# A change to a kernel

A Trainium2 kernel in raw Bass. Each change is traced through the code before it is run; then its result is given, and at the end why.

## The inputs

The reference program's inputs, by name, type and shape:

~~~text
x: float32 [6250, 256]
src: int32 [100000]
dst: int32 [100000]
edge_attr_20: float32 [100000, 20]
L0_gnn_Wf1: float32 [20, 256]
L0_gnn_bf1: float32 [256]
L0_gnn_Wf2: float32 [256, 256]
L0_gnn_bf2: float32 [256]
L0_gnn_Wu1: float32 [256, 256]
L0_gnn_bu1: float32 [256]
L0_gnn_Wu2: float32 [256, 256]
L0_gnn_bu2: float32 [256]
L0_gnn_gamma: float32 [256]
L0_gnn_beta: float32 [256]
L0_mix_Wqkv: float32 [256, 768]
L0_mix_Wproj: float32 [256, 256]
L0_mix_bproj: float32 [256]
L0_mix_ln_g: float32 [256]
L0_mix_ln_b: float32 [256]
L0_mix_Wg1: float32 [256, 64]
L0_mix_bg1: float32 [64]
L0_mix_Wg2: float32 [64, 256]
L0_mix_bg2: float32 [256]
L0_ffn_W_fx: float32 [256, 512]
L0_ffn_b_fx: float32 [512]
L0_ffn_W_x: float32 [256, 512]
L0_ffn_b_x: float32 [512]
L0_ffn_W_slice: float32 [64, 64]
L0_ffn_b_slice: float32 [64]
L0_ffn_W_q: float32 [64, 64]
L0_ffn_W_k: float32 [64, 64]
L0_ffn_W_v: float32 [64, 64]
L0_ffn_W_out: float32 [512, 256]
L0_ffn_b_out: float32 [256]
L0_ffn_temperature: float32 [1, 8, 1, 1]
~~~

## The kernel

This version passes the check below. Parts that the changes do not touch are left out, as marked.

~~~python
from contextlib import ExitStack
import concourse.bass as bass
from concourse import mybir
from concourse.alu_op_type import AluOpType as ALU
F32 = mybir.dt.float32
F32R = mybir.dt.float32r
I32 = mybir.dt.int32
I16 = mybir.dt.int16
U8 = mybir.dt.uint8
ACT = mybir.ActivationFunctionType
X = mybir.AxisListType.X
ds = bass.ds
P = 128
NODES, C = 6250, 256
CB = C // P
# ... lines 16 to 26 left out
EPAD = NCH * EC
TRASH = NODES
PAD_SRC = NODES + P
# ... lines 30 to 41 left out
PAIRS = ET // 2
# ... lines 43 to 47 left out
FH, FD, FG = 8, 64, 64
HG = FH * FG
HGB = HG // P
# ... lines 51 to 68 left out
def combine_moments(nc, dve, m, t0, n, step, base):
# ... lines 70 to 72 left out
    nc.vector.tensor_tensor(s, half(1), half(4), ALU.add).then_inc(step, 1)
    nc.vector.tensor_tensor(d, half(1), half(4), ALU.subtract).then_inc(step, 1)
    nc.vector.tensor_tensor(q, half(2), half(5), ALU.add).then_inc(step, 1)
    dve.wait_ge(step, base + 3)
    nc.vector.tensor_scalar(cut(m.mean), s, 0.5, None, ALU.mult).then_inc(step, 1)
    nc.vector.scalar_tensor_tensor(out=d, in0=d, scalar=0.25, in1=d, op0=ALU.mult,
                                   op1=ALU.mult).then_inc(step, 1)
    nc.vector.tensor_scalar(q, q, 1.0 / C, EPS, ALU.mult, ALU.add).then_inc(step, 1)
    dve.wait_ge(step, base + 6)
    nc.vector.tensor_tensor(cut(m.rstd), q, d, ALU.add).then_inc(step, 1)
# ... lines 83 to 87 left out
def row_moments(nc, dve, m, var, t0, n, step, base):
# ... lines 89 to 91 left out
    nc.vector.tensor_tensor(s, half(1), half(4), ALU.add).then_inc(step, 1)
    nc.vector.tensor_tensor(d, half(1), half(4), ALU.subtract).then_inc(step, 1)
    nc.vector.tensor_tensor(q, half(2), half(5), ALU.add).then_inc(step, 1)
    dve.wait_ge(step, base + 3)
    nc.vector.tensor_scalar(cut(m.mean), s, 0.5, None, ALU.mult).then_inc(step, 1)
    nc.vector.scalar_tensor_tensor(out=d, in0=d, scalar=0.25, in1=d, op0=ALU.mult,
                                   op1=ALU.mult).then_inc(step, 1)
    dve.wait_ge(step, base + 5)
    nc.vector.scalar_tensor_tensor(out=cut(var), in0=q, scalar=1.0 / C, in1=d, op0=ALU.mult,
                                   op1=ALU.add).then_inc(step, 1)
    dve.wait_ge(step, base + 6)
    nc.vector.tensor_scalar(cut(m.rstd), cut(var), EPS, None, ALU.add).then_inc(step, 1)
def opening(nc, sem, sb, g):
# ... lines 105 to 165 left out
    mat, r2_step = sem("a_mat"), sem("a_r2_step")
# ... lines 167 to 177 left out
    with nc.Block() as block:
        @block.sync
        def _(sp):
            def clear(k, n):
                flat = g.sums_dram[k].rearrange("(p r) c -> p (r c)", p=P)
                width = g.zeros.shape[1]
                sp.dma_start(flat[:, n * width:(n + 1) * width], g.zeros).then_inc(g.table_clear[k], 16)
            def load_x(k, t0, n):
                sp.dma_start(x[:, t0:t0 + n, :], split_rows(g.x_dram, t0, n)).then_inc(x_in[k], 16)
            load_x(0, 0, GT)
            sp.dma_start(wf1_raw[:], g.w["gnn_Wf1"]).then_inc(wf1_in, 16)
            sp.dma_start(src_i, g.src_cols).then_inc(cols_in, 16)
            sp.dma_start(g.dst_all[:], g.dst_cols).then_inc(cols_in, 16)
            for k in (1, 2):
                load_x(k, X_PARTS[k] * GT, (X_PARTS[k + 1] - X_PARTS[k]) * GT)
            load_x(3, X_PARTS[3] * GT, NT - 1 - X_PARTS[3] * GT)
            sp.wait_ge(cleared, CLEAR_TAIL)
            sp.dma_start(x[0:TAIL, NT - 1, :], g.x_dram[(NT - 1) * P:NODES, :]).then_inc(x_in[3], 16)
            sp.wait_ge(filled, FILL_ZEROS)
            pieces = [(k, n) for n in range(CLEARS) for k in range(TABLES)]
            for k in range(NG):
                sp.wait_ge(high_ready, k + 1)
                sp.wait_ge(low_ready, k + 1)
                sp.dma_start(
                    g.xhl_dram[2 * k * GC:2 * (k + 1) * GC, :].rearrange("(t p k) c -> p t (k c)", p=P, k=2),
                    halves[k % 2][:].rearrange("p t k c -> p t (k c)").bitcast(F32)).then_inc(halves_out[k % 2], 16)
                for t, n in pieces[len(pieces) * k // NG:len(pieces) * (k + 1) // NG]:
                    clear(t, n)
            sp.wait_ge(wf1_ready, 4)
            for h in range(2):
                for rows, part in ((ATTR_HIGH[h][0], wf1_high), (ATTR_HIGH[h][1], wf1_low), (ATTR_LOW[h], wf1_high)):
                    sp.dma_start(g.wf1_parts[rows:rows + EF, h, :].bitcast(F32), part[:].bitcast(F32)).then_inc(wf1_out, 16)
            sp.wait_ge(wf1_out, 96)
            sp.wait_ge(r2_step, 5)
            sp.dma_start(g.r2_dram.rearrange("(t p) -> t p", p=P), r2_rows[:]).then_inc(rows_out, 16)
            for k in range(2):
                sp.wait_ge(halves_out[k], 16 * len(range(NG)[k::2]))
            sp.wait_ge(rows_out, 32)
        @block.gpsimd
        def _(pool):
            G = nc.gpsimd
            G.memset(g.zeros, 0.0).then_inc(filled, 1)
            G.memset(g.ident[:], 0.0).then_inc(filled, 1)
            G.memset(earlier[:], 1.0).then_inc(filled, 1)
            pool.wait_ge(filled, FILL_SQUARES)
            G.affine_select(out=g.ident[:], in_=g.ident[:], compare_op=ALU.not_equal, fill=1.0,
                            base=0, pattern=[[-1, P]], channel_multiplier=1).then_inc(filled, 1)
            G.affine_select(out=earlier[:], in_=earlier[:], compare_op=ALU.is_gt, fill=0.0,
                            base=0, pattern=[[-1, P]], channel_multiplier=1).then_inc(filled, 1)
            G.iota(trash_i[:], pattern=[[0, 1]], base=TRASH, channel_multiplier=1).then_inc(filled, 1)
            G.iota(g.first_w[:].bitcast(I32), pattern=[[0, 1]], base=FIRST_EXP << 23,
                   channel_multiplier=-(1 << 23)).then_inc(filled, 1)
            pool.wait_ge(ids_in, 32)
            G.tensor_copy(src16, ids[0]).then_inc(filled, 1)
            for k in range(NG):
                pool.wait_ge(high_ready, k + 1)
                G.tensor_tensor(halves[k % 2][:, :, 1, :], x[:, rows_in(k), :],
                                halves[k % 2][:, :, 0, :].bitcast(F32), ALU.subtract).then_inc(low_ready, 1)
        @block.tensor
        def _(pe):
            T = nc.tensor
# ... lines 239 to 280 left out
            for k in range(NG):
# ... lines 282 to 287 left out
                if k == 0:
                    for b in range(CB):
                        mm = T.matmul(side[0:GH, 0:1], g.wg1[:, b, :], g.ln_b[:, b:b + 1], start=b == 0, stop=b == CB - 1)
                    mm.then_inc(mat, 1)
# ... lines 292 to 297 left out
            T.transpose(side[0:NT, 0:P], var2[:], g.ident[:]).then_inc(mat, 1)
# ... lines 299 to 302 left out
            mm.then_inc(mat, 1)
# ... lines 304 to 308 left out
            mm.then_inc(mat, 1)
# ... lines 310 to 314 left out
            mm.then_inc(mat, 1)
        @block.scalar
        def _(act):
            A = nc.scalar
            for k, rows in enumerate((g.src_rows, g.dst_rows)):
                act.dma_start(ids[k], rows).then_inc(ids_in, 16)
            with nc.allow_non_contiguous_dma(reason="bias columns: a few hundred elements"):
                for t, src in g.weights:
                    act.dma_start(t[:], src).then_inc(weights_in, 16)
# ... lines 324 to 329 left out
            def root(k):
                act.wait_ge(step, MOMENT_STEPS * (k + 1))
                here = m.rstd[:, rows_in(k)]
                A.activation(here, here, ACT.Sqrt).then_inc(std_ready, 1)
            def copy_xT(k):
                for n in range(4):
                    act.wait_ge(turned, 4 * k + n + 1)
                    tiles = pair_tiles(n)
                    A.activation(
                        g.xT[:, :, ds(k * GC + n * 2 * P, len(tiles) * P)].rearrange("p f (t n) -> p f t n", n=P),
                        turn[n % 2][:, 0:len(tiles) * C].rearrange("p (t f n) -> p f t n", f=CB, n=P),
                        ACT.Copy).then_inc(xT_ready, 1)
            def high_half(k):
                if k >= 2:
                    act.wait_ge(halves_out[k % 2], 16 * (k // 2))
                A.activation(halves[k % 2][:, :, 0, :], x[:, rows_in(k), :], ACT.Copy).then_inc(high_ready, 1)
            def expo(k):
# ... lines 347 to 349 left out
                if k:
                    A.activation(fade[k % 2][:], fade_log[:], ACT.Exp).then_inc(faded, 1)
# ... lines 352 to 378 left out
            A.activation(var2[:], var2[:], ACT.Sqrt).then_inc(spread_ab, 1)
        @block.vector
        def _(dve):
# ... lines 382 to 390 left out
            def normalise(k):
# ... lines 392 to 395 left out
                for t in range(k * GT, (k + 1) * GT):
                    V.tensor_scalar(x[:, t, :], x[:, t, :], m.mean[:, t:t + 1], m.rstd[:, t:t + 1],
                                    ALU.subtract, ALU.mult).then_inc(xn_ready, 1)
# ... lines 399 to 424 left out
            def add_group(k):
                dve.wait_ge(k_exp, 4 * k + 4)
                V.tensor_tensor(k_both[:], k_part[k % 2][:, :, 0], k_part[k % 2][:, :, 1], ALU.add).then_inc(sum_step, 1)
# ... lines 428 to 434 left out
                V.tensor_tensor(k_tot[:], k_tot[:], fade[k % 2][:], ALU.mult).then_inc(sum_step, 1)
# ... lines 436 to 441 left out
                V.tensor_tensor(k_tot[:], k_tot[:], k_both[:], ALU.add).then_inc(sum_step, 1)
# ... lines 443 to 460 left out
            V.tensor_scalar(extremes[:, 0, :], extremes[:, 0, :], float(NPAD - HALF), None, ALU.min).then_inc(win_step, 1)
            dve.wait_ge(win_step, 3)
            V.tensor_tensor(extremes[:, 1, :], extremes[:, 1, :], extremes[:, 0, :], ALU.subtract).then_inc(win_step, 1)
            V.tensor_tensor(offset.rearrange("c (t e) -> c t e", e=PC), dst_in,
                            extremes[:, 0, :].unsqueeze(2).to_broadcast([NCH, PAIRS, PC]), ALU.subtract).then_inc(offset_step, 1)
# ... lines 466 to 471 left out
            V.tensor_reduce(g.half_f[:], earlier[:].rearrange("p (e k) -> p e k", k=2)[:, :, 1], X,
                            ALU.add).then_inc(cols_ready, 1)
            V.tensor_copy(trash_f[:], trash_i[:]).then_inc(cols_ready, 1)
            V.tensor_scalar(g.first_limit[:], g.first_w[:], 2.5, None, ALU.mult).then_inc(cols_ready, 1)
            row_stats(0)
            dve.wait_ge(cols_ready, 4)
            V.tensor_scalar(g.to_trash[:], g.src_f[:], trash_f[:, 0:1], -1.0, ALU.subtract, ALU.mult).then_inc(cols_ready, 1)
# ... lines 479 to 484 left out
            for k in range(NG):
# ... lines 486 to 491 left out
                if k == 1:
                    dve.wait_ge(weights_in, ALL_WEIGHTS)
                    dve.wait_ge(mat, 1)
                    V.tensor_tensor(g.bg1f[:], side[0:GH, 0:1], g.bg1[:], ALU.add).then_inc(fold, 1)
# ... lines 496 to 515 left out
            V.tensor_tensor(var2[:], var[:], m.rstd[:], ALU.mult).then_inc(r2_step, 1)
            dve.wait_ge(r2_step, 1)
            V.tensor_tensor(var2[:], var2[:], m.rstd[:], ALU.mult).then_inc(r2_step, 1)
# ... lines 519 to 521 left out
            V.tensor_scalar(var2[:], var2[:], EPS, None, ALU.add).then_inc(r2_step, 1)
# ... lines 523 to 525 left out
            dve.wait_ge(mat, 2)
# ... lines 527 to 529 left out
            dve.wait_ge(mat, 3)
            V.tensor_copy(gram[:].rearrange("p b n -> p (b n)"), g.ps[0][:]).then_inc(stage, 1)
            dve.wait_ge(cleared, CLEAR_HEADS)
            dve.wait_ge(mat, 4)
            dve.wait_ge(stage, 2)
            for f in range(CB):
                V.scalar_tensor_tensor(out=ctx_m[:, f, :], in0=g.ps[1][:, ds(f * P, P)], scalar=k_inv[:, f:f + 1],
                                       in1=head_mask[:], op0=ALU.mult, op1=ALU.mult).then_inc(stage, 1)
            dve.wait_ge(mat, 5)
# ... lines 539 to 593 left out
def messages_and_attention(nc, sem, sb, g):
# ... lines 595 to 622 left out
    late_in = [sem(f"e_late_in{j}") for j in range(PAIRS)]
# ... lines 624 to 660 left out
    with nc.Block() as block:
        @block.sync
        def _(sp):
# ... lines 664 to 724 left out
        def _(pool):
            def gather(c, j):
# ... lines 727 to 733 left out
                for t in range(2):
                    n = ET * c + 2 * j + t
                    nc.gpsimd.indirect_dma_start(
                        gathered[:, j, t, :], None, g.xhl_dram,
                        bass.IndirectOffsetOnAxis(ap=g.dst_all[:, n:n + 1], axis=0), element_offset=C,
                        compute_op=ALU.add).then_inc(late_in[j], 16)
            def scatter(c, j):
                pool.wait_ge(out_ready, PAIRS * c + j + 1)
                pool.wait_ge(sum_ready, PAIRS * c + j + 1)
                for t in range(2 * j, 2 * j + 2):
# ... lines 744 to 749 left out
                    nc.gpsimd.indirect_dma_start(
                        g.sums_dram[k], bass.IndirectOffsetOnAxis(ap=out_idx[:, ET * c + t:ET * c + t + 1], axis=0),
                        summed[c % 2][:, t, 0:C], None, compute_op=ALU.add).then_inc(added[k], 16)
# ... lines 753 to 762 left out
            with pool.Else():
                for j in range(PAIRS):
                    pool.sem_inc(late_in[j], 32 * NCH)
# ... lines 766 to 771 left out
        def _(pe):
            T = nc.tensor
# ... lines 774 to 872 left out
        def _(act):
            A = nc.scalar
            def silu(c, h, f):
# ... lines 876 to 878 left out
                A.activation(hidT[:, h, f, :], hps[:], ACT.Silu, bias=g.bf1[:, f:f + 1]).then_inc(hid_ready, 1)
            def copy_sums(c, p, j):
# ... lines 881 to 885 left out
                A.activation(summed[p][:, ds(2 * j, 2), :], sps[:, :, 0:XW], ACT.Copy).then_inc(sum_ready, 1)
            def high_attr(i, p):
# ... lines 888 to 891 left out
                A.activation(attr_parts[:, p, :], attr[:, p, :], ACT.Copy).then_inc(attr_rounded, 1)
            def high_half(c, j):
                act.wait_ge(msg_ready, PAIRS * c + j + 1)
                A.activation(msg_high[:, j % 2, :, 0:C], msg[:, j % 2, :, :], ACT.Copy).then_inc(high_ready, 1)
            def copy_rows(c, j):
# ... lines 897 to 899 left out
                A.activation(gathered[:, j, :, :], gps[:].rearrange("p (t c) -> p t c", c=C),
                             ACT.Copy).then_inc(gath_copied, 1)
# ... lines 902 to 920 left out
            def output(s, place):
                if place - 2 in AT_HIDDEN:
# ... lines 923 to 925 left out
                    A.activation(cols, cols, ACT.Gelu, bias=g.bg1f[:, 0:1]).then_inc(hid_done, 1)
                if place - 1 in AT_GATE:
# ... lines 928 to 933 left out
                    A.activation(gate[:, f, ds(h * HC, HC)], bankK[:, 0:HC], ACT.Tanh, scale=0.5,
                                 bias=g.bg2h[:, f:f + 1]).then_inc(k_free, 1)
# ... lines 936 to 942 left out
        def _(dve):
# ... lines 944 to 948 left out
            def indicate(i, p, j):
# ... lines 950 to 954 left out
                V.tensor_tensor(spread[:, j % 2, :], id_row[:, p, ds(2 * EC + j * PC, PC)],
                                g.half_f[:].to_broadcast([P, PC]), ALU.is_equal).then_inc(spread_ready, 1)
# ... lines 957 to 969 left out
            def out_rows(c, p, j):
                dve.wait_ge(sum_ready, PAIRS * c + j + 1)
                here = ds(c * ET + 2 * j, 2)
                V.scalar_tensor_tensor(out=redirect[:, j % 2, :], in0=summed[p][:, ds(2 * j, 2), C], scalar=g.first_limit[:, 0:1],
                                       in1=g.to_trash[:, here], op0=ALU.is_gt, op1=ALU.mult).then_inc(redirected, 1)
                dve.wait_ge(redirected, PAIRS * c + j + 1)
                V.tensor_tensor(out_idx[:, here], redirect[:, j % 2, :], g.src_f[:, here], ALU.add).then_inc(out_ready, 1)
            def message(c, j):
                dve.wait_ge(gath_copied, PAIRS * c + j + 1)
                dve.wait_ge(late_in[j], 32 * (c + 1))
# ... lines 980 to 982 left out
                V.tensor_tensor(msg[:, j % 2, :, :], fps[j % 2][:].rearrange("p (t c) -> p t c", c=C),
                                gathered[:, j, :, :], ALU.mult).then_inc(msg_ready, 1)
# ... lines 985 to 1002 left out
            def output(s, place):
                if place - 1 in AT_HIDDEN:
# ... lines 1005 to 1007 left out
                    V.tensor_tensor(hid[:, ds(h * HC, HC)], bankK[0:GH, 0:HC], r2[:, ds(h * HC, HC)],
                                    ALU.mult).then_inc(scaled, 1)
                    dve.wait_ge(scaled, 2 * s + h + 1)
                    dve.sem_inc(k_free, 1)
                if place in AT_SUM:
# ... lines 1013 to 1015 left out
                    for t in pair_tiles(k):
                        op = V.tensor_scalar(res[:, t, :], res[:, t, :], g.sum_scale[:, ds(s * GT + t, 1)],
                                             g.sum_shift[:, ds(s * GT + t, 1)], ALU.mult, ALU.add)
                    op.then_inc(presum_ready, 1)
                if place - 1 in AT_QUERY:
# ... lines 1021 to 1025 left out
                    V.scalar_tensor_tensor(out=cols, in0=cols, scalar=1.0, in1=bankT[:, 0:HC], op0=ALU.add,
                                           op1=ALU.mult).then_inc(t_free, 1)
                if place - 1 in AT_PROJ:
# ... lines 1029 to 1033 left out
                    V.tensor_tensor(res[:, here, :], bankK[:, 0:len(tiles) * C].rearrange("p (t c) -> p t c", c=C),
                                    res[:, here, :], ALU.add).then_inc(res_ready, 1)
# ... lines 1036 to 1040 left out
            V.tensor_copy(edge_f[:, 0, :, :, 0], g.first_w[:].unsqueeze(2).to_broadcast([P, 2, 2])).then_inc(cols_ready, 1)
# ... lines 1042 to 1063 left out
def update_nodes(nc, sem, sb, g):
    w = g.w
    wx_t = sb("wx_t", [FD, FH, C], F32)
    w_slice = sb("w_slice", [FD, FG], F32)
    b_x = sb("b_x", [FD, FH], F32)
    b_slice = sb("b_slice", [1, FG], F32)
    temp = sb("temp", [P, FH], F32)
    inv_temp = sb("inv_temp", [P, FH], F32)
    bias = sb("slice_bias", [1, HG], F32)
# ... lines 1073 to 1108 left out
    scale = sb("bn_scale", [P, CB], F32)
# ... lines 1110 to 1112 left out
    spread = flat[1][0:BIAS_ROWS, 0:HG]
# ... lines 1114 to 1119 left out
    heads = lambda ap: ap.rearrange("p (h n) -> p h n", h=FH)
    wide = lambda ap, n: ap.unsqueeze(2).to_broadcast([n, FH, FG])
# ... lines 1122 to 1131 left out
    with nc.Block() as block:
        @block.sync
        def _(sp):
            def load(u, k):
                n = len(unit_tiles(u))
                sp.dma_start(part[u % SETS][:, k, 0:n, :], split_rows(g.sums_dram[k], UNIT_AT[u], n))\
                  .then_inc(parts_in[u % SETS], 16)
            for u in range(UNITS):
                if u >= SETS:
                    sp.wait_ge(agg_ready, u - SETS + 1)
                for k in range(1, TABLES):
                    load(u, k)
                if u >= SETS:
                    sp.wait_ge(turned, PAIRS_BEFORE[u - SETS + 1])
                load(u, 0)
            sp.wait_ge(agg_ready, UNITS)
            sp.wait_ge(turned, PAIRS_BEFORE[UNITS])
            half = NT // 2
            sp.dma_start(g.res[:, 0:half, :], split_rows(g.res_dram, 0, half)).then_inc(res_in, 16)
            sp.dma_start(g.res[:, half:NT, :], split_rows(g.res_dram, half, NT - half)).then_inc(res_in, 16)
        @block.tensor
        def _(pe):
            def turn_sums(u):
                pe.wait_ge(agg_ready, u + 1)
                for k, tiles in enumerate(unit_pairs(u)):
                    if u:
                        pe.wait_ge(turn_low, min(PAIRS_BEFORE[u - 1] + k + 1, PAIRS_BEFORE[u]))
                    for i, t in enumerate(tiles):
                        for b in range(CB):
                            mm = nc.tensor.transpose(turn[k][:, ds((i * CB + b) * P, P)],
                                                     part[u % SETS][:, 0, t - UNIT_AT[u], ds(b * P, P)], g.ident[:])
# ... lines 1163 to 1199 left out
            for b in range(CB):
                for h in range(FH):
                    nc.tensor.matmul(g.ps[b][:, ds(h * FG, FG)], wx_t[:, h, ds(b * P, P)], w_slice[:],
                                     start=True, stop=True)
            for h in range(FH):
                mm = nc.tensor.matmul(g.ps[2][0:1, ds(h * FG, FG)], b_x[:, h:h + 1], w_slice[:], start=True, stop=True)
            mm.then_inc(folded, 1)
            pe.wait_ge(fold, FOLD_BIAS)
            nc.tensor.matmul(g.ps[3][0:BIAS_ROWS, :], ends[:], bias[:], start=True, stop=True).then_inc(folded, 1)
            for u in range(UNITS):
                pe.wait_ge(norm_ready, CB * (u + 1))
                for k, tiles in enumerate(unit_pairs(u)):
# ... lines 1212 to 1214 left out
                    for i, t in enumerate(tiles):
                        for f in range(CB):
                            mm = nc.tensor.transpose(bps[n % 4][:, ds((i * CB + f) * P, P)],
                                                     hT[:, f, ds(t * P, P)], g.ident[:])
                    mm.then_inc(back_made, 1)
        @block.scalar
        def _(act):
            A = nc.scalar
            with nc.allow_non_contiguous_dma(reason="bias columns: a few hundred elements"):
                for t, src in weights:
                    act.dma_start(t[:], src).then_inc(weights_in, 16)
                act.dma_start(wx_t[:], w["ffn_W_xT"]).then_inc(slice_in, 16)
                act.dma_start(w_slice[:], w["ffn_W_slice"]).then_inc(slice_in, 16)
                act.dma_start(b_x[:], w["ffn_b_x"].rearrange("(h d) -> d h", h=FH)).then_inc(slice_in, 16)
                act.dma_start(b_slice[:], as_row(w["ffn_b_slice"])).then_inc(slice_in, 16)
                act.dma_start(temp[:], w["ffn_temperature"].rearrange("a h b c -> (a b c) h").to_broadcast([P, FH]))\
                  .then_inc(slice_in, 16)
            def high_sums(u):
                if u:
                    act.wait_ge(hid_made, CB * u)
                for k, tiles in enumerate(unit_pairs(u)):
                    act.wait_ge(turned, PAIRS_BEFORE[u] + k + 1)
                    A.activation(by_tile(agg_high[:, :, pair_cols(k, tiles)]), by_block(turn[k], tiles),
                                 ACT.Copy).then_inc(turn_high, 1)
            def silu(u, f):
# ... lines 1240 to 1242 left out
                A.activation(hidT[u % 2][:, f, 0:size(u)], ups[f][:, 0:size(u)], ACT.Silu,
                             bias=g.bu1[:, f:f + 1]).then_inc(hid_ready, 1)
            def round_hidden(u, f):
# ... lines 1246 to 1248 left out
                A.activation(hid_high[u % 2][:, f, 0:size(u)], hidT[u % 2][:, f, 0:size(u)],
                             ACT.Copy).then_inc(hid_rounded, 1)
            def copy_h(u, f):
                act.wait_ge(h_made, CB * u + f + 1)
                A.activation(hT[:, f, cols_of(u)], hps[f][:, 0:size(u)], ACT.Identity,
                             bias=g.bu2[:, f:f + 1]).then_inc(h_ready, 1)
# ... lines 1255 to 1269 left out
            A.activation(sd[:], sd[:], ACT.Sqrt).then_inc(chain, 1)
            act.wait_ge(chain, 8)
            for u in range(UNITS):
                for f in range(CB):
                    cols = hT[:, f, cols_of(u)]
                    A.activation(cols, cols, ACT.Identity, bias=shift[:, f:f + 1],
                                 scale=scale[:, f:f + 1]).then_inc(norm_ready, 1)
            act.wait_ge(step, MOMENT_STEPS)
            A.activation(m.rstd[:], m.rstd[:], ACT.Sqrt).then_inc(root, 1)
        @block.gpsimd
        def _(pool):
            G = nc.gpsimd
            def late_sums(u):
                pool.wait_ge(parts_in[u % SETS], g.rows_loaded[u % SETS] + 64 * (u // SETS + 1))
                c, d = (part[u % SETS][:, k, 0:len(unit_tiles(u)), :] for k in (2, 3))
                G.tensor_tensor(c, c, d, ALU.add).then_inc(late_ready, 1)
            def low_hidden(u, f):
                pool.wait_ge(hid_rounded, CB * u + f + 1)
                here = slice(0, size(u))
                G.tensor_tensor(hid_low[u % 2][:, f, here], hidT[u % 2][:, f, here],
                                hid_high[u % 2][:, f, here].bitcast(F32), ALU.subtract).then_inc(hid_lowered, 1)
            late_sums(0)
            late_sums(1)
            for u in range(UNITS):
                for f in range(CB):
                    low_hidden(u, f)
                if u + 2 < UNITS:
                    late_sums(u + 2)
        @block.vector
        def _(dve):
            V = nc.vector
            def gather_sums(u):
                dve.wait_ge(parts_in[u % SETS], g.rows_loaded[u % SETS] + 64 * (u // SETS + 1))
                a, b, c = (part[u % SETS][:, k, 0:len(unit_tiles(u)), :] for k in range(3))
                V.tensor_tensor(a, a, b, ALU.add).then_inc(two_ready, 1)
                dve.wait_ge(two_ready, u + 1)
                dve.wait_ge(late_ready, u + 1)
                V.tensor_tensor(a, a, c, ALU.add).then_inc(agg_ready, 1)
# ... lines 1308 to 1316 left out
            def fold_slices():
                dve.wait_ge(fold, 5)
                dve.wait_ge(folded, 1)
                V.tensor_tensor(heads(bias[:]), heads(g.ps[2][0:1, :]),
                                b_slice[:].unsqueeze(1).to_broadcast([1, FH, FG]), ALU.add).then_inc(fold, 1)
                dve.wait_ge(fold, 6)
                V.tensor_tensor(heads(bias[:]), heads(bias[:]), wide(inv_temp[0:1, :], 1),
                                ALU.mult).then_inc(fold, 1)
                for b in range(CB):
                    V.tensor_tensor(heads(w_logit[:, b, :]), heads(g.ps[b][:]), wide(inv_temp[:], P),
                                    ALU.mult).then_inc(logit_w, 1)
# ... lines 1328 to 1367 left out
            V.tensor_scalar(sd[:], mv[:, :, 1], EPS, None, ALU.add).then_inc(chain, 1)
# ... lines 1369 to 1372 left out
            V.tensor_tensor(scale[:], g.gamma[:], sd[:], ALU.mult).then_inc(chain, 1)
            dve.wait_ge(chain, 6)
            V.tensor_tensor(shift[:], mv[:, :, 0], scale[:], ALU.mult).then_inc(chain, 1)
# ... lines 1376 to 1378 left out
            for u in range(UNITS):
                for k, tiles in enumerate(unit_pairs(u)):
# ... lines 1381 to 1383 left out
                    V.tensor_tensor(here, bps[n % 4][:, 0:len(tiles) * C].rearrange("p (t c) -> p t c", c=C),
                                    here, ALU.add).then_inc(back_ready, 1)
# ... lines 1386 to 1392 left out
def slice_tokens(nc, sem, sb, g):
# ... lines 1394 to 1417 left out
    ex = [sb(f"ex_{p}", [P, HG], F32) for p in range(RING)]
    wh = [sb(f"wh_{p}", [P, HG], F32R) for p in range(2)]
    wl = [sb(f"wl_{p}", [P, HG], F32R) for p in range(2)]
    neg_max = [sb(f"neg_max{p}", [P, FH], F32) for p in range(2)]
    tot = [sb(f"tot{p}", [P, FH], F32) for p in range(2)]
# ... lines 1423 to 1427 left out
    heads = lambda ap: ap.rearrange("p (h n) -> p h n", h=FH)
    wide = lambda ap: ap.unsqueeze(2).to_broadcast([P, FH, FG])
    blocks = lambda ap: ap.rearrange("p (b n) -> p b n", b=CB)
    def is_before(t, bound):
        return isinstance(t, int) and t < bound
    def exists(t):
        return not (isinstance(t, int) and t >= NT)
    def over_tiles(eng, step):
        for t in range(RING):
            step(t, t)
        whole = (NT - 2) // RING
        with eng.Fori(1, whole) as i:
            for r in range(RING):
                step(RING * i + r, r)
# ... lines 1442 to 1447 stand in the diff
                pe.wait_ge(x2_ready, t + 1)
                if not is_before(t, 1):
                    pe.wait_ge(xT_low, t)
                for b in range(CB):
                    mm = nc.tensor.transpose(tps[:, ds(b * P, P)], x2[r][:, ds(b * P, P)], g.ident[:])
                mm.then_inc(turned, 1)
            def logits(t, r):
                bank = lps[r % 2][:]
                pe.wait_ge(xT_low, t + 1)
                if not is_before(t, 2):
                    pe.wait_ge(shifted, t - 1)
                nc.tensor.matmul(bank, g.ones2[:], g.logit_bias[:], start=True, stop=False)
# ... lines 1460 to 1464 left out
            def turn_w(t, r):
# ... lines 1466 to 1468 left out
                for q in range(HGB):
                    mm = nc.tensor.transpose(wps[:, ds(q * P, P)], ex[r][:, ds(q * P, P)], g.ident[:])
                mm.then_inc(w_turned, 1)
            def tokens(t, r):
# ... lines 1473 to 1475 left out
                for x, y in ((wh, x2h), (wh, x2l), (wl, x2h)):
                    if x is wl:
                        pe.wait_ge(w_low, 2 * t + 2)
                    for q in range(HGB):
# ... lines 1480 to 1496 left out
        @block.scalar
        def _(act):
            A = nc.scalar
            def copy_xT(t, r):
                act.wait_ge(turned, t + 1)
                A.activation(xTh[r % 2][:], blocks(tps[:, 0:C]), ACT.Copy).then_inc(xT_high, 1)
            def expo(t, r):
                act.wait_ge(shifted, t + 1)
                A.activation(ex[r][:], ex[r][:], ACT.Exp).then_inc(exp_ready, 1)
            def copy_w(t):
                act.wait_ge(w_turned, t + 1)
                A.activation(g.wT[:, :, ds(t * P, P)], wps[:].rearrange("p (q n) -> p q n", q=HGB),
                             ACT.Copy).then_inc(wT_ready, 1)
            def round_both(t, r):
                act.wait_ge(x2_ready, t + 1)
                if is_known(t, NT - 1):
                    act.wait_ge(tok_made, t - 1)
                A.activation(x2h[r % 2][:], x2[r][:], ACT.Copy).then_inc(x_high, 1)
                act.wait_ge(w_ready, t + 1)
                for k in range(2):
                    cols = ds(k * HG // 2, HG // 2)
                    A.activation(wh[r % 2][:, cols], ex[r][:, cols], ACT.Copy).then_inc(w_high, 1)
            def step(t, r):
                if not is_before(t, LAG):
                    copy_w(t - LAG)
                if exists(t + 1):
                    copy_xT(t + 1, (r + 1) % RING)
                expo(t, r)
                if not is_before(t, 1):
                    round_both(t - 1, (r - 1) % RING)
            copy_xT(0, 0)
            over_tiles(act, step)
            round_both(NT - 1, (NT - 1) % RING)
            for t in range(NT - LAG, NT):
                copy_w(t)
        @block.gpsimd
        def _(pool):
            G = nc.gpsimd
            def low_halves(t, r):
                pool.wait_ge(x_high, t + 1)
                G.tensor_tensor(x2l[r % 2][:], x2[r][:], x2h[r % 2][:].bitcast(F32), ALU.subtract).then_inc(x_low, 1)
                for k in range(2):
                    cols = ds(k * HG // 2, HG // 2)
                    pool.wait_ge(w_high, 2 * t + k + 1)
                    G.tensor_tensor(wl[r % 2][:, cols], ex[r][:, cols], wh[r % 2][:, cols].bitcast(F32),
                                    ALU.subtract).then_inc(w_low, 1)
            def step(t, r):
                if not is_before(t, 1):
                    low_halves(t - 1, (r - 1) % RING)
            over_tiles(pool, step)
            low_halves(NT - 1, (NT - 1) % RING)
        @block.vector
        def _(dve):
            V = nc.vector
            def normalise(t, r):
                if not is_before(t, RING):
                    dve.wait_ge(x_low, t - RING + 1)
                V.tensor_scalar(x2[r][:, 0:C], g.res[:, t, :], m.mean[:, ds(t, 1)], m.rstd[:, ds(t, 1)],
                                ALU.subtract, ALU.mult).then_inc(x2_ready, 1)
# ... lines 1556 to 1559 left out
            def shift(t, r):
                dve.wait_ge(logit_made, t + 1)
                V.tensor_reduce(neg_max[r % 2][:], heads(lps[r % 2][:]), X, ALU.max, negate=True).then_inc(max_ready, 1)
                dve.wait_ge(max_ready, t + 1)
                V.tensor_tensor(heads(ex[r][:]), heads(lps[r % 2][:]), wide(neg_max[r % 2][:]),
                                ALU.add).then_inc(shifted, 1)
            def divide(t, r):
                dve.wait_ge(exp_ready, t + 1)
                V.tensor_reduce(tot[r % 2][:], heads(ex[r][:]), X, ALU.add).then_inc(sum_ready, 1)
                dve.wait_ge(sum_ready, t + 1)
                V.reciprocal(tot[r % 2][:], tot[r % 2][:]).then_inc(inv_ready, 1)
                dve.wait_ge(inv_ready, t + 1)
                V.tensor_tensor(heads(ex[r][:]), heads(ex[r][:]), wide(tot[r % 2][:]), ALU.mult).then_inc(w_ready, 1)
            def step(t, r):
                if exists(t + 2):
                    normalise(t + 2, (r + 2) % RING)
                shift(t, r)
                if exists(t + 1):
                    low_xT(t + 1, (r + 1) % RING)
                if not is_before(t, 1):
                    divide(t - 1, (r - 1) % RING)
            for r in range(RING):
                V.memset(x2[r][:, C:C + 1], 1.0).then_inc(ones_ready, 1)
                V.memset(x2[r][:, C + 1:XW], 0.0).then_inc(ones_ready, 1)
            dve.wait_ge(ones_ready, 2 * RING)
            normalise(0, 0)
            normalise(1, 1)
# ... lines 1587 to 1711 stand in the diff
    m_ready = sem("j_m_ready")
    high_ready = sem("j_high_ready")
    low_ready = sem("j_low_ready")
    m_high = sb("m_high", [P, HGB, C], F32R)
    m_low = sb("m_low", [P, HGB, C], F32R)
    w_high = [sb(f"w_high{p}", [P, HGB, P], F32R) for p in range(2)]
    w_low = [sb(f"w_low{p}", [P, HGB, P], F32R) for p in range(2)]
    multiplied = sem("j_multiplied")
    yps = g.ps
    with nc.Block() as block:
        @block.tensor
        def _(pe):
            pe.wait_ge(m_ready, 2)
            for u in range(NT):
                if u % 2 == 0 and u >= 16:
                    pe.wait_ge(ready, u // 2 - 7)
                out = yps[u // 2 % 8][:, ds(u % 2 * C, C)]
                nc.tensor.matmul(out, g.ones2[:], g.b_out[:], start=True, stop=False)
                pe.wait_ge(high_ready, u + 1)
                for x, y in ((w_high, m_high), (w_high, m_low), (w_low, m_high)):
                    if x is w_low:
                        pe.wait_ge(low_ready, u + 1)
                    for q in range(HGB):
                        mm = nc.tensor.matmul(out, x[u % 2][:, q, :], y[:, q, :], start=False,
                                              stop=x is w_low and q == HGB - 1)
                mm.then_inc(multiplied, 1)
        @block.scalar
        def _(act):
            for u in range(NT):
                if u >= 2:
                    act.wait_ge(multiplied, u - 1)
                nc.scalar.activation(w_high[u % 2][:], g.wT[:, :, ds(u * P, P)], ACT.Copy).then_inc(high_ready, 1)
        @block.vector
        def _(dve):
            nc.vector.tensor_copy(m_high[:], g.m_out[:]).then_inc(m_ready, 1)
            dve.wait_ge(m_ready, 1)
            nc.vector.tensor_tensor(m_low[:], g.m_out[:], m_high[:].bitcast(F32), ALU.subtract).then_inc(m_ready, 1)
            def low(u):
                dve.wait_ge(high_ready, u + 1)
                if u >= 2:
                    dve.wait_ge(multiplied, u - 1)
                nc.vector.tensor_tensor(w_low[u % 2][:], g.wT[:, :, ds(u * P, P)], w_high[u % 2][:].bitcast(F32),
                                        ALU.subtract).then_inc(low_ready, 1)
            def add(k):
                n = min(2, NT - 2 * k)
                dve.wait_ge(multiplied, 2 * k + n)
                here = g.res[:, ds(2 * k, n), :]
                nc.vector.tensor_tensor(here, yps[k % 8][:, 0:n * C].rearrange("p (t c) -> p t c", c=C), here,
                                        ALU.add).then_inc(ready, 1)
            for u in range(NT):
                low(u)
                if u % 2 and u >= 3:
                    add(u // 2 - 1)
            add(NT // 2 - 1)
            add(NT // 2)
        @block.sync
        def _(sp):
            done = 0
            whole = NT - 1
            for t0 in range(0, whole, 8):
                sp.wait_ge(ready, t0 // 2 + 4)
                sp.dma_start(split_rows(g.out_dram, t0, 8), g.res[:, t0:t0 + 8, :]).then_inc(stored[0], 16)
                done += 16
            sp.wait_ge(ready, -(-NT // 2))
            sp.dma_start(g.out_dram[whole * P:NODES, :], g.res[0:TAIL, whole, :]).then_inc(stored[1], 16)
            sp.wait_ge(stored[0], done)
            sp.wait_ge(stored[1], 16)
def gps_layer(nc, w, x, attr_rows, src_rows, src_cols, dst_cols, dst_rows, out):
    with ExitStack() as ctx:
        def sem(name):
            return ctx.enter_context(nc.semaphore(name))
        def sb(name, shape, dt):
            return ctx.enter_context(nc.sbuf_tensor(name, shape, dt))
# ... lines 1785 to 1798 left out
        ps = {b: ctx.enter_context(nc.psum_tensor(f"bank{b}", [P, 512], F32)) for b in range(4)}
# ... lines 1800 to 1802 left out
        g.ps = [ps[b] for b in range(8)]
        g.ident = sb("ident", [P, P], F32)
# ... lines 1805 to 1824 left out
            g.base_i = sb_mix("base_i", [1, NW], I32)
            g.wide_i = sb_mix("wide_i", [1, 1], I32)
            g.first_w = sb_mix("first_w", [P, 1], F32)
            g.first_limit = sb_mix("first_limit", [P, 1], F32)
            g.sum_scale = sb_mix("sum_scale", [P, NT], F32)
            g.sum_shift = sb_mix("sum_shift", [P, NT], F32)
            scoped(opening, g)
            scoped(messages_and_attention, g)
        g.res = sb("res", [P, NT, C], F32)
        g.logit_high = sb("logit_high", [P, CB, HG], F32R)
        g.logit_low = sb("logit_low", [P, CB, HG], F32R)
        g.logit_bias = sb("logit_bias", [BIAS_ROWS, HG], F32R)
        scoped(update_nodes, g)
# ... lines 1838 to 1843 stand in the diff
            scoped(slice_output, g)
def kernel(**inputs):
    import numpy as np
    from concourse import bacc
    from concourse.bass_utils import run_bass_kernel_spmd
    a = {k: np.asarray(v) for k, v in inputs.items()}
    attr_T = np.zeros((EF, EPAD), np.float32)
    attr_T[:, :EDGES] = a["edge_attr_20"].T
    halves = attr_T.reshape(EF, NCH, 2, EC // 2).transpose(1, 2, 0, 3)
    attr_rows = np.zeros((NCH, P, EC // 2), np.float32)
    for h in range(2):
        for row in ATTR_HIGH[h] + (ATTR_LOW[h],):
            attr_rows[:, row:row + EF, :] = halves[:, h]
    src = np.full((EPAD,), PAD_SRC, np.int32)
    src[:EDGES] = a["src"]
    dst = np.full((EPAD,), a["dst"][-1], np.int32)
    dst[:EDGES] = a["dst"]
    arrays = {
        "x": a["x"], "attr_rows": attr_rows.reshape(NCH * P, EC // 2), "src_rows": src.reshape(NCH, EC),
        "src_cols": np.ascontiguousarray(src.reshape(-1, P).T),
        "dst_cols": np.ascontiguousarray(dst.reshape(-1, P).T),
# ... lines 1865 to 1867 left out
    weights["mix_WqT"] = np.ascontiguousarray(weights["mix_Wqkv"][:, :C].T)
    weights["ffn_W_xT"] = np.ascontiguousarray(weights.pop("ffn_W_x").reshape(C, FH, FD).transpose(2, 1, 0))
# ... lines 1870 to 1878 left out
~~~

## The check

Each version is built for the chip and then run in the instruction-level simulator with its race detector on. The run must end, and the outputs must be finite and agree with the reference within bounds. A version can fail by a data race, a semaphore race, a deadlock, NaN or inf, wrong values, a read of memory that it has not written, or a refusal by the build. The simulator fills memory that was never written with NaN and refuses most reads of bytes that still belong to an earlier tile. The race detector takes semaphore waits and drains, with what follows from them, as order. Queue order serves between TensorE's matmuls and transposes, except in the row-tile case below; on another engine it does not order a compute instruction's write after an earlier compute instruction's read, whatever the distance. It also counts as data races, when nothing orders them, two engines on one PSUM bank and 32-partition quadrant, reads included; two matmuls from different row tiles of one tiling mode into one bank and quadrant; and two Pool instructions in which different Q7 cores both read or both write the same 16 partitions, the cores being counted from each operand's start partition. A wait on an engine's compute instruction covers its earlier compute instructions. Most reads of SBUF or PSUM bytes last written under another tensor's name are refused, padding included.

## Change 1, to the kernel above

~~~diff
--- before.py
+++ after.py
@@ -1442,6 +1442,11 @@
         for t in range(RING * whole, NT):
             step(t, t % RING)
     with nc.Block() as block:
+        @block.sync
+        def _(sp):
+            with nc.allow_non_contiguous_dma(reason="bias columns: a few hundred elements"):
+                for t, src in g.late_weights:
+                    sp.dma_start(t[:], src).then_inc(g.late_in, 16)
         @block.tensor
         def _(pe):
             def turn_x(t, r):
@@ -1587,125 +1592,156 @@
             low_xT(0, 0)
             over_tiles(dve, step)
             divide(NT - 1, (NT - 1) % RING)
+def attention_weights(sb, g):
+    w = g.w
+    g.w_fx = sb("w_fx", [P, CB, FH * FD], F32)
+    g.b_fxT = sb("b_fxT", [FD, FH], F32)
+    g.w_q, g.w_k, g.w_v = (sb(name, [FD, FD], F32) for name in ("w_q", "w_k", "w_v"))
+    return ((g.w_fx, w["ffn_W_fx"].rearrange("(b p) n -> p b n", p=P)),
+            (g.b_fxT, w["ffn_b_fx"].rearrange("(h d) -> d h", h=FH)),
+            (g.w_q, w["ffn_W_q"]), (g.w_k, w["ffn_W_k"]), (g.w_v, w["ffn_W_v"]))
 def slice_attention(nc, sem, sb, g):
     w = g.w
-    w_fx = sb("w_fx", [P, CB, FH * FD], F32)
-    b_fx = sb("b_fx", [1, FH * FD], F32)
-    w_q = sb("w_q", [FD, FD], F32)
-    w_k = sb("w_k", [FD, FD], F32)
-    w_v = sb("w_v", [FD, FD], F32)
     w_out = sb("w_out", [FD, FH, C], F32)
+    ones = sb("ones_fd", [1, FD], F32)
     norm = sb("norm", [P, HGB, 2], F32)
     tok = sb("tok", [P, HGB, XW], F32)
     tokT = sb("tokT", [P, CB, HG], F32)
     share = sb("share", [1, HG], F32)
+    shared_bias = sb("shared_bias", [FD, HG], F32)
     fxT = sb("fxT", [FD, HG], F32)
     qT = sb("qT", [FD, HG], F32)
     kT = sb("kT", [FD, HG], F32)
-    v = sb("v", [FG, FH * FD], F32)
+    vT = sb("vT", [FD, HG], F32)
     at = sb("at", [FG, HG], F32)
     atT = sb("atT", [FG, HG], F32)
     neg = sb("neg", [FG, FH], F32)
     tot = sb("a_tot", [FG, FH], F32)
-    oT = qT
-    loaded = sem("i_loaded")
+    loaded = g.late_in
     vec = sem("i_vec")
     mat = sem("i_mat")
-    expo = sem("i_exp")
+    act_done = sem("i_act")
     acc = g.ps[4:8]
+    WEIGHTS_IN = 16 * len(g.late_weights)
+    TURNED, SHARED, FX, Q, K, V_MADE, LOGITS = range(1, 8)
+    OUT_HEADS = LOGITS + FH // 2
+    TURNED_BACK = OUT_HEADS + 1
     heads = lambda ap: ap.rearrange("p (h n) -> p h n", h=FH)
-    wide = lambda ap: ap.unsqueeze(2).to_broadcast([FG, FH, FG])
+    wide = lambda ap, n: ap.unsqueeze(2).to_broadcast([n, FH, FG])
+    def out_pair(k):
+        if k < HGB // 2:
+            return tok[0:FG, 2 * k:2 * k + 2, 0:C]
+        return tokT[0:FG, k - HGB // 2, :].rearrange("p (h n) -> p h n", h=2)
+    def product_bank(k):
+        return g.ps[(0, 1, 2, 3)[k]]
+    def out_bank(q):
+        return g.ps[5 + q // 2]
     with nc.Block() as block:
         @block.sync
         def _(sp):
-            for t, src in ((w_fx, w["ffn_W_fx"].rearrange("(b p) n -> p b n", p=P)),
-                           (b_fx, w["ffn_b_fx"].rearrange("(a n) -> a n", a=1)),
-                           (w_q, w["ffn_W_q"]), (w_k, w["ffn_W_k"]), (w_v, w["ffn_W_v"]),
-                           (w_out, w["ffn_W_out"].rearrange("(h d) n -> d h n", h=FH))):
-                sp.dma_start(t[:], src).then_inc(loaded, 16)
+            sp.dma_start(w_out[:], w["ffn_W_out"].rearrange("(h d) n -> d h n", h=FH)).then_inc(loaded, 16)
         @block.vector
         def _(dve):
             V = nc.vector
+            V.memset(ones[:], 1.0).then_inc(vec, 1)
             for q in range(HGB):
                 V.tensor_scalar(norm[:, q, 0:1], acc[q][:, C:C + 1], EPS, None, ALU.add).then_inc(vec, 1)
-            dve.wait_ge(vec, 4)
+            dve.wait_ge(vec, 5)
             V.reciprocal(norm[:, :, 1], norm[:, :, 0]).then_inc(vec, 1)
-            dve.wait_ge(vec, 5)
+            dve.wait_ge(vec, 6)
             for q in range(HGB):
                 V.tensor_scalar(tok[:, q, :], acc[q][:, 0:XW], norm[:, q, 1:2], None, ALU.mult).then_inc(vec, 1)
-            dve.wait_ge(mat, 1)
-            for b in range(CB):
-                V.tensor_copy(tokT[:, b, :], g.ps[b][:]).then_inc(vec, 1)
+            dve.wait_ge(mat, TURNED)
             V.tensor_copy(share[:], g.ps[2][0:1, :]).then_inc(vec, 1)
-            dve.wait_ge(mat, 2)
-            V.tensor_copy(fxT[:], g.ps[3][0:FD, :]).then_inc(vec, 1)
-            dve.wait_ge(mat, 3)
-            V.tensor_copy(qT[:], g.ps[4][0:FD, :]).then_inc(vec, 1)
-            V.tensor_copy(kT[:], g.ps[5][0:FD, :]).then_inc(vec, 1)
-            V.tensor_copy(v[:], g.ps[6][0:FG, :]).then_inc(vec, 1)
-            dve.wait_ge(mat, 4)
+            V.tensor_copy(tokT[:, 1, :], g.ps[1][:]).then_inc(vec, 1)
+            dve.wait_ge(loaded, WEIGHTS_IN)
+            dve.wait_ge(mat, SHARED)
+            V.tensor_tensor(heads(shared_bias[:]), heads(g.ps[4][0:FD, :]), wide(g.b_fxT[:], FD),
+                            ALU.mult).then_inc(vec, 1)
+            dve.wait_ge(vec, 13)
+            dve.wait_ge(mat, FX)
+            V.tensor_tensor(fxT[:], g.ps[3][0:FD, :], shared_bias[:], ALU.add).then_inc(vec, 1)
+            dve.wait_ge(mat, Q)
+            V.tensor_copy(qT[:], g.ps[5][0:FD, :]).then_inc(vec, 1)
+            dve.wait_ge(mat, K)
+            V.tensor_copy(kT[:], g.ps[6][0:FD, :]).then_inc(vec, 1)
+            dve.wait_ge(mat, LOGITS)
             V.tensor_reduce(neg[:], heads(g.ps[7][0:FG, :]), X, ALU.max, negate=True).then_inc(vec, 1)
             dve.wait_ge(vec, 17)
-            V.tensor_tensor(heads(at[:]), heads(g.ps[7][0:FG, :]), wide(neg[:]), ALU.add).then_inc(vec, 1)
-            dve.wait_ge(expo, 1)
+            V.tensor_tensor(heads(at[:]), heads(g.ps[7][0:FG, :]), wide(neg[:], FG), ALU.add).then_inc(vec, 1)
+            dve.wait_ge(act_done, 3)
             V.tensor_reduce(tot[:], heads(at[:]), X, ALU.add).then_inc(vec, 1)
             dve.wait_ge(vec, 19)
             V.reciprocal(tot[:], tot[:]).then_inc(vec, 1)
             dve.wait_ge(vec, 20)
-            V.tensor_tensor(heads(at[:]), heads(at[:]), wide(tot[:]), ALU.mult).then_inc(vec, 1)
-            dve.wait_ge(mat, 5)
-            V.tensor_copy(atT[:], g.ps[0][0:FG, :]).then_inc(vec, 1)
-            dve.wait_ge(mat, 6)
-            V.tensor_copy(oT[:], g.ps[1][0:FD, :]).then_inc(vec, 1)
-            dve.wait_ge(mat, 7)
-            for q in range(HGB):
-                V.tensor_copy(g.m_out[:, q, :], g.ps[2 + q][:, 0:C])
+            V.tensor_tensor(heads(at[:]), heads(at[:]), wide(tot[:], FG), ALU.mult).then_inc(vec, 1)
+            dve.wait_ge(mat, TURNED_BACK)
+            V.tensor_copy(atT[:], g.ps[4][0:FG, :]).then_inc(vec, 1)
+            for k in range(2):
+                dve.wait_ge(mat, TURNED_BACK + k + 1)
+                V.tensor_copy(g.m_out[:, 2 * k:2 * k + 2, :], out_bank(2 * k)[:].rearrange("p (q c) -> p q c", c=C))
         @block.scalar
         def _(act):
+            A = nc.scalar
+            act.wait_ge(mat, TURNED)
+            A.activation(tokT[:, 0, :], g.ps[0][:], ACT.Copy).then_inc(act_done, 1)
+            act.wait_ge(mat, V_MADE)
+            A.activation(vT[:], g.ps[1][0:FD, :], ACT.Copy).then_inc(act_done, 1)
             act.wait_ge(vec, 18)
-            nc.scalar.activation(at[:], at[:], ACT.Exp, scale=float(FD) ** -0.5).then_inc(expo, 1)
+            A.activation(at[:], at[:], ACT.Exp, scale=float(FD) ** -0.5).then_inc(act_done, 1)
+            for k in range(FH // 2):
+                act.wait_ge(mat, LOGITS + k + 1)
+                A.activation(out_pair(k), product_bank(k)[0:FG, :].rearrange("p (h n) -> p h n", h=2),
+                             ACT.Copy).then_inc(act_done, 1)
         @block.tensor
         def _(pe):
             T = nc.tensor
             for q in range(HGB):
-                pe.wait_ge(vec, 5 + q + 1)
+                pe.wait_ge(vec, 6 + q + 1)
                 for b in range(CB):
                     T.transpose(g.ps[b][:, ds(q * P, P)], tok[:, q, ds(b * P, P)], g.ident[:])
                 mm = T.transpose(g.ps[2][0:1, ds(q * P, P)], tok[:, q, C:C + 1], g.ident[:])
             mm.then_inc(mat, 1)
-            pe.wait_ge(loaded, 96)
+            pe.wait_ge(vec, 11)
+            T.matmul(g.ps[4][0:FD, :], ones[:], share[:], start=True, stop=True).then_inc(mat, 1)
+            pe.wait_ge(loaded, WEIGHTS_IN)
             pe.wait_ge(vec, 12)
+            pe.wait_ge(act_done, 1)
             for h in range(FH):
                 out = g.ps[3][0:FD, ds(h * FG, FG)]
                 for b in range(CB):
-                    T.matmul(out, w_fx[:, b, ds(h * FD, FD)], tokT[:, b, ds(h * FG, FG)], start=b == 0, stop=False)
-                mm = T.matmul(out, b_fx[:, ds(h * FD, FD)], share[:, ds(h * FG, FG)], start=False, stop=True)
+                    mm = T.matmul(out, g.w_fx[:, b, ds(h * FD, FD)], tokT[:, b, ds(h * FG, FG)], start=b == 0,
+                                  stop=b == CB - 1)
             mm.then_inc(mat, 1)
-            pe.wait_ge(vec, 13)
-            T.matmul(g.ps[4][0:FD, :], w_q[:], fxT[:], start=True, stop=True)
-            T.matmul(g.ps[5][0:FD, :], w_k[:], fxT[:], start=True, stop=True)
-            for h in range(FH):
-                mm = T.matmul(g.ps[6][0:FG, ds(h * FD, FD)], fxT[:, ds(h * FG, FG)], w_v[:], start=True, stop=True)
-            mm.then_inc(mat, 1)
+            pe.wait_ge(vec, 14)
+            T.matmul(g.ps[5][0:FD, :], g.w_q[:], fxT[:], start=True, stop=True).then_inc(mat, 1)
+            T.matmul(g.ps[6][0:FD, :], g.w_k[:], fxT[:], start=True, stop=True).then_inc(mat, 1)
+            T.matmul(g.ps[1][0:FD, :], g.w_v[:], fxT[:], start=True, stop=True).then_inc(mat, 1)
             pe.wait_ge(vec, 16)
             for h in range(FH):
                 mm = T.matmul(g.ps[7][0:FG, ds(h * FG, FG)], qT[:, ds(h * FG, FG)], kT[:, ds(h * FG, FG)],
                               start=True, stop=True)
             mm.then_inc(mat, 1)
+            pe.wait_ge(loaded, WEIGHTS_IN + 16)
+            pe.wait_ge(act_done, 2)
+            for k in range(FH // 2):
+                for h in (2 * k, 2 * k + 1):
+                    mm = T.matmul(product_bank(k)[0:FG, ds(h % 2 * C, C)], vT[:, ds(h * FG, FG)], w_out[:, h, :],
+                                  start=True, stop=True)
+                mm.then_inc(mat, 1)
             pe.wait_ge(vec, 21)
             for h in range(FH):
-                mm = T.transpose(g.ps[0][0:FG, ds(h * FG, FG)], at[:, ds(h * FG, FG)], g.ident[0:FG, 0:FG])
+                mm = T.transpose(g.ps[4][0:FG, ds(h * FG, FG)], at[:, ds(h * FG, FG)], g.ident[0:FG, 0:FG])
             mm.then_inc(mat, 1)
             pe.wait_ge(vec, 22)
             for h in range(FH):
-                mm = T.matmul(g.ps[1][0:FD, ds(h * FG, FG)], v[:, ds(h * FD, FD)], atT[:, ds(h * FG, FG)],
-                              start=True, stop=True)
-            mm.then_inc(mat, 1)
-            pe.wait_ge(vec, 23)
-            for h in range(FH):
-                mm = T.matmul(g.ps[2 + h // 2][ds(h % 2 * FG, FG), 0:C], oT[:, ds(h * FG, FG)], w_out[:, h, :],
-                              start=True, stop=True)
-            mm.then_inc(mat, 1)
+                if h % 2 == 0:
+                    pe.wait_ge(act_done, 3 + h // 2 + 1)
+                q = h // 2
+                mm = T.matmul(out_bank(q)[ds(h % 2 * FG, FG), ds(q % 2 * C, C)], atT[:, ds(h * FG, FG)],
+                              out_pair(q)[:, h % 2, :], start=True, stop=True)
+                if h % 4 == 3:
+                    mm.then_inc(mat, 1)
 def slice_output(nc, sem, sb, g):
     ready = sem("j_ready")
     stored = [sem(f"j_stored{p}") for p in range(2)]
@@ -1838,6 +1874,8 @@
         with ExitStack() as late:
             sb_late = lambda *a: late.enter_context(nc.sbuf_tensor(*a))
             g.m_out = sb_late("m_out", [P, HGB, C], F32)
+            g.late_in = sem("late_in")
+            g.late_weights = attention_weights(sb_late, g)
             g.wT = sb_late("wT", [P, HGB, NPAD], F32)
             scoped(slice_tokens, g)
             scoped(slice_attention, g)
~~~

### Trace

1. Hunks in order.
 - `slice_tokens` gains a sync section: five DMAs from `g.late_weights`, each +16 on `g.late_in`.
 - `attention_weights` is new: `w_fx`, `b_fxT`, `w_q`, `w_k`, `w_v`.
 - `slice_attention` tensors: `ones`, `shared_bias`, `vT` added; `b_fx`, `v`, `oT` gone; `loaded = g.late_in`; `expo` becomes `act_done`.
 - sync: only the `w_out` DMA remains, +16 on the same semaphore.
 - vector, scalar and tensor sections: renumbered `vec`, `mat`, `act_done`; banks 0 to 7 reassigned.
 - `gps_layer`: semaphore `late_in` and the weights allocated in the `late` scope before `wT`.

2. The `vec` ladder. `ones` 1; four norms 2 to 5; reciprocal 6; tok q=0..3 gives 7 to 10; share 11; `tokT[:,1]` 12; shared_bias 13; fxT 14; qT 15; kT 16; neg 17; at 18; tot 19; reciprocal 20; at 21; atT 22. PE waits 6+q+1 = 7..10, then 11, 12, 14, 16, 21, 22. DVE's own waits 5, 6, 13, 17, 19, 20 each follow the needed producer. ACT waits 18. All agree.

3. The `mat` ladder. TURNED 1, SHARED 2, FX 3, Q 4, K 5, V_MADE 6, LOGITS 7, pairs 8 to 11, TURNED_BACK = OUT_HEADS+1 = 12, then h=3 gives 13 and h=7 gives 14. DVE's last waits are 13 and 14. `act_done`: tokT 1, vT 2, exp 3, pairs 4 to 7; PE waits 3+h//2+1 = 4..7. The counts match.

4. Is there a cycle? PE products wait for act_done 2, and ACT's vT copy needs mat 6, already issued. ACT's exp needs vec 18, which needs mat 7, issued before the products. The transposes need vec 21, which needs exp. No engine waits for something behind its own wait.

5. Banks. SHARED writes bank 4 after vec 11, past the DVE reads of `acc[0]` at vec 10. FX in bank 3 has no reader earlier in this block. Q, K in banks 5 and 6 follow vec 14. V writes bank 1, whose DVE read was vec 12. Logits in bank 7 come after vec 10.
 Products: bank 0 was read by ACT at act_done 1; bank 1 was read for vT at act_done 2, and `pe.wait_ge(act_done, 2)` stands before the loop; bank 2 was read at vec 11; bank 3 at vec 14. During a product into bank k+1, ACT reads bank k.
 Transposes back use bank 4, read at vec 13. The finals use banks 5, 5, 6, 6, read at vec 15 and 16, with DVE reading 5 while PE writes 6. No bank is shared by two engines unordered.

6. Do accumulation bits harm? FX runs start at b=0 and stop at b=1 per h, with columns of h completed before the next start clears bits. All other groups are single matmuls; the Trainium skill's PSUM page says a first matmul clears bits, not data. The finals put h odd at partitions 64 to 127, contraction always at partition 0, so only column tiles differ, not row tiles.

7. Values. shared_bias[d,h,n] = share[h,n]·b_fx[h,d], the old rank-one term. vT = w_vᵀ·fxT, so product[n,c] = Σ v[n,e]·w_out[e,h,c]; the final Σ at[m,n]·product[n,c] is the old result reassociated. `out_pair` 0 and 1 overlay tok, 2 and 3 overlay tokT[0:64]; ACT writes after mat 8, and PE's transposes and FX precede that in order. Each pair is [64,2,256] from 512 columns. Shapes agree.

8. Operands. shared_bias and fxT each take one PSUM input and one SBUF input starting at partition 0. ACT and DVE alone touch PSUM. `b_fxT` is loaded inside the permission for non-contiguous DMA. `w_fx` adds 2·512·4 = 4096 bytes, `b_fxT` 32 and the three squares 768, held through `slice_tokens`; the whole total cannot be formed from the printed lines.

9. First writers. `w_fx`, `b_fxT`, `w_q`, `w_k`, `w_v` are each filled by one DMA, `w_out` by its own, and `ones` by memset at vec 1, before PE's wait of 11. Whether the reads of the five come after their DMAs rests on `loaded`.

10. The loaded semaphore. `g.late_weights` has five entries, so `WEIGHTS_IN` = 80. In `slice_tokens`, `sp.dma_start(t[:], src).then_inc(g.late_in, 16)` is issued five times, and the section ends with no wait. No other added line there waits on `late_in`. Then `slice_attention`'s sync section issues `w_out` with `.then_inc(loaded, 16)` on the same semaphore, with no wait in front. DVE does `dve.wait_ge(loaded, WEIGHTS_IN)`, and PE the same before FX, while six DMAs can bring 96.
 Can 80 be reached without all five? Four weights plus `w_out` make 64 + 16 = 80, and partial increments mix as well. The Trainium skill's DMA page states that DMAs sharing a semaphore can satisfy a wait before the earlier one has landed, and that completion is not FIFO per issuing engine. Both being on the SP queue therefore gives no order.

11. Does the block boundary close it? A boundary between the two blocks orders engine instructions; the SP has merely issued the five DMAs, and their completion is observed only through `late_in`. The printed kernel elsewhere spells out its DMA completions, such as `sp.wait_ge(rows_out, 32)` at the end of a block. The earlier text issued six loads and waited for the full 96, a total only all six can meet; the new split into 80 and 96 loses that. The later `WEIGHTS_IN + 16` = 96 is a full total and is sound. In time, 49 tiles of work pass before `w_out` is issued, so the data would most likely be there and values right; the order, though, is not established by any wait.

12. Weighing. Counts, banks, values and shapes close. What remains is the wait of 80 on `late_in`, which increments of `w_out` can meet in place of one of the five weights. A detector that works from waits should report this semaphore race; the unprotected reads of `w_fx` and `b_fxT` follow from it. The doubt is whether the boundary between blocks counts as completing DMAs, which the printed lines do not show. The forecast is a semaphore race.

Verdict before the run: it fails with a semaphore race (chance of passing: 32 in 100).

### Result

The version failed with a semaphore race.

~~~text
SemaphoreRace: DVE (I-32096) waits for semaphore $225 late_in >= 80, which can be met by SP (I-31002) (incremented it to 16), SP (I-31003) (incremented it to 32), SP (I-31004) (incremented it to 48), SP (I-31005) (incremented it to 64), SP (I-31006) (incremented it to 80) and also by SP (I-31003) (incremented it to 32), SP (I-31004) (incremented it to 48), SP (I-31005) (incremented it to 64), SP (I-31006) (incremented it to 80), SP (I-32077) (incremented it to 96): on hardware the wait may pass after either.
~~~

## Trying a fix

Step 10 found it: I-31002 to I-31006 are the five weight loads, I-32077 the `w_out` load, I-32096 DVE's wait of 80. The second list drops I-31002, `w_fx`. `w_out` can be made to start after 80 is reached; one SP wait supplies that for the DVE and PE waits.

~~~diff
--- before.py
+++ after.py
@@ -1640,4 +1640,5 @@
         @block.sync
         def _(sp):
+            sp.wait_ge(loaded, WEIGHTS_IN)
             sp.dma_start(w_out[:], w["ffn_W_out"].rearrange("(h d) n -> d h n", h=FH)).then_inc(loaded, 16)
         @block.vector
~~~

With SP waiting for 80, the increments of `w_out` are ordered after all five that the DVE and PE waits count, so they cannot replace any. The total stays 96, and no semaphore or memory is added. No deadlock arises, because the five loads were issued in the previous block. The remaining risk is a second fault hidden behind the first; the bank and overlay orders recounted from the code show none. Chance of passing: 90 in 100.

The patched version passed the check.

The run confirms that SP's wait of 80 before the `w_out` load closes the race; the patched version was not run on a chip. It cures the fault: the five increments that the DVE and PE waits count now come before the sixth. It gives up the overlap of the `w_out` load with weight loads still in flight. A semaphore of its own for `w_out`, with PE waiting for 16 there, would keep that overlap.

## Why change 1 failed

For a wait for at least a count, an increment that it did not count is safe when ordered after the wait, or after the increments that the wait counted. The rule is that of the race check; the Trainium skill's DMA page gives the hazard behind it: DMAs in flight on one semaphore can fill each other's count. Before the change one full total of 96 protected these reads.

The page says the hazard is real on a chip. The five loads are issued in the block before, so stale weights there are likely rare; this was not run.

The trace in hindsight. The forecast was right, by the right cause. Step 10 decided it: it found the sixth increment, and its sum 64 + 16 = 80 is the second set the message prints.

Step 8 is false in "ACT and DVE alone touch PSUM": PE writes every bank too, as step 5 itself says. Step 5 puts the DVE reads of `acc[0]` at vec 10; the last is at vec 7, and vec 10 is that of `acc[3]`. Step 1 puts the semaphore in the `late` scope, but `sem` enters it on `ctx`. Nothing depended on these.

Step 11 guessed what the block boundary orders, as no printed line shows it. The result settles that doubt: the boundary did not count as completing the five DMAs for the checker. The pass of the patched version, which adds one SP wait, agrees with the closing of steps 2 to 7 as far as the simulator checks.

To carry over. When DMAs that shared one full-total wait are split across blocks, check whether the smaller threshold can be reached with an increment from a later DMA on the same semaphore. If nothing orders that DMA's increment after the wait, or after the increments that the wait counts, the wait no longer shows which data landed.
